# A change to a kernel

A Trainium2 kernel in raw Bass. Each change is traced through the code before it is run; then its result is given, and at the end why.

## The inputs

From the reference program:

~~~python
kernel_name = 'mk_gnn_preln_d4_gnn_r8_034a32'
~~~

The reference program's inputs, by name, type and shape:

~~~text
x: float32 [6250, 128]
src: int32 [100000]
dst: int32 [100000]
edge_attr_64: float32 [100000, 64]
edge_weight: float32 [100000]
edge_weight1: float32 [100000, 1]
L0_gnn_Wf1: float32 [1, 64]
L0_gnn_bf1: float32 [64]
L0_gnn_Wf2: float32 [64, 64]
L0_gnn_bf2: float32 [64]
L0_gnn_Wi1: float32 [128, 128]
L0_gnn_bi1: float32 [128]
L0_gnn_Wi2: float32 [128, 128]
L0_gnn_bi2: float32 [128]
L0_gnn_gamma: float32 [128]
L0_gnn_beta: float32 [128]
L0_gnn_mov_mean: float32 [128]
L0_gnn_mov_var: float32 [128]
L1_gnn_W: float32 [2, 128, 128]
L1_gnn_att_src: float32 [2, 128]
L1_gnn_att_dst: float32 [2, 128]
L1_gnn_bias: float32 [2, 128]
L1_gnn_gamma: float32 [2, 128]
L1_gnn_beta: float32 [2, 128]
L2_gnn_global_state: float32 [64]
L2_gnn_Wm1: float32 [128, 256]
L2_gnn_bm1: float32 [128]
L2_gnn_Wm2: float32 [128, 128]
L2_gnn_bm2: float32 [128]
L2_gnn_Wu1: float32 [128, 320]
L2_gnn_bu1: float32 [128]
L2_gnn_Wu2: float32 [128, 128]
L2_gnn_bu2: float32 [128]
L2_gnn_ln_g: float32 [128]
L2_gnn_ln_b: float32 [128]
L3_gnn_W: float32 [128, 128]
L3_gnn_att_src: float32 [8, 16]
L3_gnn_att_dst: float32 [8, 16]
L3_gnn_bias: float32 [128]
~~~

## The kernel

This version passes the check below. Parts that the changes do not touch are left out, as marked.

~~~python
from contextlib import ExitStack, contextmanager
import concourse.bass as bass
from concourse import mybir
F32 = mybir.dt.float32
I32 = mybir.dt.int32
BF16 = mybir.dt.bfloat16
ALU = mybir.AluOpType
ACT = mybir.ActivationFunctionType
AX = mybir.AxisListType
P = 128
N = 6250
E = 100000
D = 128
EA = 64
NF = 64
NODE_TILES = -(-N // P)
NB2 = NODE_TILES + NODE_TILES % 2
GN = 4
NG = -(-NODE_TILES // GN)
NBP = GN * NG
# ... lines 21 to 25 left out
G = 8
MAX_TILES = (E + NODE_TILES * (P - 1)) // P
# ... lines 28 to 33 stand in the diff
SC = 14
CHUNKS = 7
NO_NODE = 63 * P
# ... lines 37 to 42 stand in the diff
SKIP = 1 << 20
# ... lines 44 to 48 left out
class Steps:
    def __init__(self, eng, sem, start=0):
        self.eng, self.sem, self.start, self.n = eng, sem, start, 0
    def then(self, ins):
        ins.then_inc(self.sem, 1)
        self.n += 1
        self.eng.wait_ge(self.sem, self.start + self.n)
# ... lines 56 to 64 stand in the diff
    def sem(name):
        names[0] += 1
        return nc.alloc_semaphore(name=f"{name}_{names[0]}")
    @contextmanager
    def stage_of_work():
        before = nc.snapshot_sems()
# ... lines 71 to 73 left out
    def dram(name, shape, dt=F32):
        return nc.dram_tensor(name, shape, dt, kind="Internal").ap()
    def sbuf(stack, name, shape, dt=F32):
# ... lines 77 to 84 stand in the diff
    with ctx:
        def sb(name, shape, dt=F32):
            return sbuf(ctx, name, shape, dt)
        bank = [ctx.enter_context(nc.psum_tensor(f"bank{i}", [P, 512], F32)) for i in range(8)]
        iota_row = sb("iota_row", [P, P])
        ident = sb("ident", [P, P])
        ident_b = sb("ident_b", [P, P], BF16)
        zero1 = sb("zero1", [P, 1])
# ... lines 93 to 95 left out
        acc_of_s = sb("acc_of_s", [1, NTP], I32)
        X = sb("X", [P, NBP, D])
        ACC = sb("ACC", [P, NBP, AW])
        H = sb("H", [P, NBP, AW])
        XI = sb("XI", [P, NBP, D])
        Y = sb("Y", [P, NBP, D])
        edge_buf = sb("edge_buf", [P, 2 * G * (AW + RW)])
        rows = [edge_buf[:, h * G * AW:(h + 1) * G * AW].rearrange("p (j w) -> p j w", j=G) for h in range(2)]
# ... lines 104 to 122 left out
        gs_col = sb("gs_col", [64, 1])
# ... lines 124 to 130 stand in the diff
        cu_col = sb("cu_col", [P, 1])
# ... lines 132 to 159 left out
        def setup():
# ... lines 161 to 217 left out
            with stage_of_work():
# ... lines 219 to 243 left out
                with nc.Block() as block:
                    @block.sync
                    def _(sp):
# ... lines 247 to 277 left out
                        sp.dma_start(rec_d.rearrange("(k p j) w -> p k (j w)", p=P, j=G),
# ... lines 279 to 296 stand in the diff
                                                 a["edge_attr_64"][EP * WHOLE:E]).then_inc(attr_in[h], 16)
                                else:
# ... lines 299 to 308 stand in the diff
                        st.then(pool.memset(ident[:, :], 0.0))
# ... lines 310 to 356 left out
                        def scatter(i, h, dmas, columns):
# ... lines 358 to 361 left out
                            for j in range(columns):
                                pool.indirect_dma_start(rec_d, bass.IndirectOffsetOnAxis(ap=ixs[h][:, j:j + 1], axis=0),
# ... lines 364 to 370 stand in the diff
                        scatter(last, 1, 2, SC - unused)
# ... lines 372 to 374 left out
                    def _(pe):
# ... lines 376 to 385 left out
                        for q in range(2):
                            nc.tensor.matmul(bank[q][:, 0:NB2], tri[0:EP, :], count[q], start=True, stop=True)
# ... lines 388 to 394 stand in the diff
                        for n, (w, lo, hi) in enumerate(((wm1, 0, 128), (wm1, 128, 192), (wm1, 192, 256))):
                            nc.tensor.transpose(bank[4][0:hi - lo, n * P:n * P + P], w[:, lo:hi], ident[:, :]).then_inc(wT_ready, 1)
# ... lines 397 to 407 left out
# ... lines 408 to 414 stand in the diff
                            nc.tensor.transpose(bank[q][0:NB2, 0:P], upto[q], ident[:, :]).then_inc(upto_turned, 1)
# ... lines 416 to 422 left out
                    def _(act):
# ... lines 424 to 458 left out
                        def rounds(lo, hi):
                            def body(i, first):
                                for h in range(2):
# ... lines 462 to 467 left out
# ... lines 468 to 474 stand in the diff
                            rounds(c * CR, (c + 1) * CR)
# ... lines 476 to 487 left out
                    def _(dve):
# ... lines 489 to 507 left out
                        def count_round(i, first):
                            for h in range(2):
                                if not first:
                                    dve.wait_ge(loop_a, i * 2 + h - 1)
# ... lines 512 to 518 stand in the diff
                        st.then(v.tensor_scalar(count[1], count[1], 0.5, None, ALU.mult))
# ... lines 520 to 531 left out
# ... lines 532 to 540 stand in the diff
                            st.then(v.tensor_tensor(off[q], ntile[q], bank[q][:, 0:NB2], ALU.add))
# ... lines 542 to 571 left out
                        def slot_rows(c, then):
                            at = bass.ds(c * CH, CH)
                            for q in range(2):
# ... lines 575 to 579 left out
                                then(v.tensor_scalar(ei, ci, 7, G - 1, ALU.logical_shift_right, ALU.bitwise_and))
# ... lines 581 to 591 stand in the diff
                        st.then(v.scalar_tensor_tensor(cosine, wt, CUTOFF, cosine, ALU.is_le, ALU.mult))
                        for h in range(2):
                            dve.wait_ge(tanh_used[h], NF // 2)
                        for q in range(2):
                            at = slice(q * (EC // 2), (q + 1) * (EC // 2))
                            st.then(v.scalar_tensor_tensor(meta[:, at, 3:4], bank[6 + q][0:EP, 0:EC // 2].unsqueeze(2),
# ... lines 598 to 605 stand in the diff
# ... lines 606 to 625 left out
# ... lines 626 to 636 stand in the diff
# ... lines 637 to 662 left out
                    def _(dve):
                        self.dve = dve
                        work(self, nc.vector, Steps(dve, steps).then)
                    if on_pool:
                        @block.gpsimd
                        def _(pool):
                            on_pool(pool, nc.gpsimd, Steps(pool, pool_steps).then)
                            pool.sem_inc(pool_done, 1)
                    @block.scalar
                    def _(act):
                        for n in range(roots):
                            act.wait_ge(asked, n + 1)
                            nc.scalar.activation(var[:, :], var[:, :], ACT.Sqrt, bias=zero1[:, :]).then_inc(done, 1)
# ... lines 676 to 682 left out
        hid = [t[:, 0:GN * P] for t in rows_w]
        stT = [t[:, :, :].rearrange("p j w -> p (j w)")[:, 0:GN * P] for t in recs]
# ... lines 685 to 688 left out
        def take_product(dve, v, then, g, prod, taken, cols, after):
            for q in range(2):
# ... lines 691 to 701 stand in the diff
                    v, then = nc.vector, Steps(dve, steps).then
                    def prepare(g):
                        if before:
                            if normed:
                                dve.wait_ge(norm_done, g + 1)
                            before(v, then, g)
                            dve.sem_inc(ready, 1)
                    def copy(g):
# ... lines 710 to 716 stand in the diff
                        copy(0)
                    for g in range(NG):
                        if g + 2 < NG:
                            prepare(g + 2)
# ... lines 721 to 729 stand in the diff
                        table, rows_out, words = store
                        for g in range(NG):
                            sp.wait_ge(taken, g + 1)
                            sp.dma_start(table[g * GN * P:(g + 1) * GN * P, :].rearrange("(b p) w -> p b w", p=P),
                                         rows_out[:, group(g), 0:words]).then_inc(stored, 16)
                        sp.wait_ge(stored, 16 * NG)
                @block.tensor
                def _(pe):
                    def turn(g):
# ... lines 739 to 744 left out
                        for j in range(GN):
                            ins = nc.tensor.transpose(bank[g % 2][:, j * P:j * P + P], src[:, g * GN + j, 0:D], ident[:, :])
# ... lines 747 to 761 stand in the diff
# ... lines 762 to 782 left out
        def update_product(src, w1, base, w2, before, after):
# ... lines 784 to 792 stand in the diff
                    def prepare(g):
                        before(v, then, g)
                        dve.sem_inc(ready, 1)
# ... lines 796 to 807 stand in the diff
                @block.tensor
                def _(pe):
                    def turn(g):
# ... lines 811 to 815 left out
                        ins.then_inc(turned, 1)
                    def first(g):
# ... lines 818 to 824 stand in the diff
# ... lines 825 to 840 left out
                def _(act):
# ... lines 842 to 846 left out
                    def relu_hid(g):
# ... lines 848 to 854 stand in the diff
# ... lines 855 to 871 left out
                    def prepare(g):
                        before(v, then, g)
                        dve.sem_inc(ready, 1)
# ... lines 875 to 941 left out
        HALVES = ROUNDS * DEEP
        Yflat = Y[:, :, :].rearrange("p b f -> p (b f)")
# ... lines 944 to 949 left out
        adc = sb("adc", [P, NBP * 48], BF16)
        turned_buf = sb("turned_buf", [P, DEEP * G * P // 2])
        words = G * P // 2
        ohbT = [turned_buf[:, q * words:(q + 1) * words].bitcast(BF16) for q in range(DEEP)]
        attrT = [turned_buf[0:EA, h * G * P:(h + 1) * G * P] for h in range(2)]
# ... lines 955 to 960 stand in the diff
            return nc.vector.tensor_tensor(tiles_of_half(oh[h]), bank[4][:, 0:P].unsqueeze(1).to_broadcast([P, G, P]),
                                           loc.to_broadcast([P, G, P]), ALU.is_equal)
        sums = [ACC[:, :, :].rearrange("p b w -> p (b w)"), Hflat]
        def node_tiles(engine, tiles, n, halves=1):
            return nc.values_load_multi_w_load_instructions(
                tiles[0:1, bass.ds(n * G, halves * G)], engines=[engine], min_val=0,
                max_val=(NODE_TILES - 1) * (AW if tiles is not tile_of_d else 1),
                skip_runtime_bounds_check_because="setup cuts them at NODE_TILES - 1")[1]
        def known(n, least):
            return not isinstance(n, int) or n >= least
        class Places:
            def __init__(self, sets, per_bank):
                self.sets, self.per_bank, self.banks = sets, per_bank, -(-G // per_bank)
# ... lines 974 to 980 stand in the diff
            for j in range(G):
                ins = nc.tensor.matmul(places.at(q, j, w), tiles_of_half(onehots)[:, j, :], messages[:, j, 0:w],
                                       start=True, stop=True)
            return ins
        def add_sums(dve, n, q, places, accs, tiles, w, summed, signals, added):
            add_to(dve, n, q, places, accs, node_tiles(mybir.EngineType.DVE, tiles, n), w, summed, signals, added)
        def add_to(dve, n, q, places, accs, at, w, summed, signals, added):
            dve.wait_ge(summed, signals)
            for j in range(G):
                acc = accs[j % len(accs)][:, bass.ds(at[j], w)]
                if j >= len(accs) or known(n, 1):
                    dve.wait_ge(added, n * G + j + 1 - len(accs))
                nc.vector.tensor_tensor(acc, acc, places.at(q, j, w), ALU.add).then_inc(added, 1)
        def ahead(h):
            return (1, 0) if h == 0 else (0, 1)
        def layer0_dst_pass():
# ... lines 997 to 1003 left out
            with nc.Block() as block:
# ... lines 1005 to 1032 left out
                def _(dve):
# ... lines 1034 to 1066 left out
                    def body(i, last):
                        for h in range(2):
                            nh, step = ahead(h)
                            if not (last and h == 1):
# ... lines 1071 to 1077 stand in the diff
                        dve.wait_ge(kept[n], ITERS)
# ... lines 1079 to 1081 left out
                def _(pe):
# ... lines 1083 to 1102 left out
                    def body(i, last):
                        for h in range(2):
                            nh, step = ahead(h)
                            if not (last and h == 1):
# ... lines 1107 to 1113 stand in the diff
                def _(act):
# ... lines 1115 to 1122 left out
                            nc.scalar.copy(ohbT[h][:, at], bank[n][:, :]).then_inc(narrowed, 1)
# ... lines 1124 to 1137 stand in the diff
        def layer0_src_pass():
# ... lines 1139 to 1142 left out
            summed, added, odd_cleared, iota_in_psum = (sem(n) for n in ("summed", "added", "odd_cleared", "iota_in_psum"))
            msg_v = msg_d.rearrange("(k p j) w -> k p (j w)", p=P, j=G)
            places = [XI[:, :, :].rearrange("p b f -> p (b f)"), edge_buf[:, :]]
# ... lines 1146 to 1153 stand in the diff
                    def body(i, first):
# ... lines 1155 to 1161 left out
                    looped(sp, rounds, body)
# ... lines 1163 to 1169 stand in the diff
                                pool.sem_inc(poolt, 1)
# ... lines 1171 to 1179 left out
                    pool.wait_ge(gmax_set, 2)
# ... lines 1181 to 1187 stand in the diff
                            nc.scalar.activation(onehots[q], onehots[q], ACT.Relu, bias=one1[:, :], scale=-1.0) \
                                .then_inc(oh_ready[q], 1)
                    looped(act, rounds, body)
                @block.vector
                def _(dve):
# ... lines 1193 to 1195 left out
# ... lines 1196 to 1221 stand in the diff
# ... lines 1222 to 1231 left out
# ... lines 1232 to 1244 stand in the diff
# ... lines 1245 to 1279 left out
            with nc.Block() as block:
# ... lines 1281 to 1295 left out
                def _(pool):
                    pool.wait_ge(maxed, 1)
                    pool.partition_all_reduce(gmax_all[:, 0:heads], gmax[:, 0:heads], P, bass.bass_isa.ReduceOp.max) \
                        .then_inc(reduced, 1)
                    looped(pool, ROUNDS, lambda r, first: [gather_rows(pool, r, q, first, table, w, pe_done, 2, ix_ready, rows_in)
                                                           for q in range(DEEP)])
                @block.vector
                def _(dve):
# ... lines 1304 to 1307 left out
                    def half(r, q, n):
# ... lines 1309 to 1324 left out
                        if heads > 1:
                            dve.wait_ge(probs, (n + 1) * exps)
                            split = "p j (k c) -> p j k c"
                            nc.vector.tensor_tensor(ring[q][:, :, 0:D].rearrange(split, c=c),
# ... lines 1329 to 1335 stand in the diff
# ... lines 1336 to 1377 left out
        def mlp_pass(table, meanwhile):
# ... lines 1379 to 1384 stand in the diff
                sem(n) for n in ("first_turn", "edge_done", "at_ready", "added_rows", "hid_ready", "summed", "added"))
            rec_v = rec_d.rearrange("(k p j) w -> k p (j w)", p=P, j=G)
            with nc.Block() as block:
                @block.gpsimd
                def _(pool):
                    looped(pool, ROUNDS, lambda r, first: [gather_rows(pool, r, q, first, table, D, summed, 1, ix_ready, rows_in)
# ... lines 1391 to 1396 stand in the diff
                            sp.wait_ge(edge_done, n - 2 if known(n, 4) else 1)
# ... lines 1398 to 1400 left out
                        if known(n, DEEP):
                            sp.wait_ge(summed, n - DEEP + 1)
# ... lines 1403 to 1410 stand in the diff
                        for k in range(2):
                            hv = ring[q][:, 4 * k:4 * k + 4, 0:D]
                            nc.vector.tensor_tensor(hv, hv, bank[2 + k][:, :].rearrange("p (j f) -> p j f", f=D),
# ... lines 1414 to 1424 stand in the diff
# ... lines 1425 to 1444 left out
# ... lines 1445 to 1450 stand in the diff
# ... lines 1451 to 1469 left out
                    def half(r, q, n):
                        if exists(n + 2):
# ... lines 1472 to 1477 stand in the diff
                    each_half(pe, half)
        def gat_product(l, heads, table, normed, before=None):
# ... lines 1480 to 1511 left out
        def scaled(g, f, i):
            for b in range(g * GN, (g + 1) * GN):
                ins = nc.scalar.activation(XI[:, b, :], i[:, b, 0:D], f, bias=shift[:, b:b + 1], scale=var[:, b:b + 1])
# ... lines 1515 to 1527 stand in the diff
                    def _(pe):
                        nc.tensor.transpose(bank[3][0:NBP, 0:P], has_edge[:, :], ident[:, :]).then_inc(flags_in_psum, 1)
                    @block.sync
# ... lines 1531 to 1540 stand in the diff
                        scaled(g, ACT.Identity, t).then_inc(norm_done, 1)
                    act.wait_ge(asked, 1)
                    nc.scalar.activation(var[:, :], var[:, :], ACT.Sqrt, bias=zero1[:, :]).then_inc(done, 1)
# ... lines 1544 to 1610 left out
# ... lines 1611 to 1629 stand in the diff
# ... lines 1630 to 1659 left out
                def _(dve):
                    then = Steps(dve, steps).then
                    weights_of_nodes(nc.vector, then, 8)
                    for n in range(4):
                        finish(dve, nc.vector, then, n)
# ... lines 1665 to 1690 left out
~~~

## The check

Each version is built for the chip and then run in the instruction-level simulator with its race detector on. The run must end, and the outputs must be finite and agree with the reference within bounds. A version can fail by a data race, a semaphore race, a deadlock, NaN or inf, wrong values, a read of memory that it has not written, or a refusal by the build. The simulator fills memory that was never written with NaN and refuses most reads of bytes that still belong to an earlier tile.

## Change 1, to the kernel above

~~~diff
--- before.py
+++ after.py
@@ -28,6 +28,9 @@
 NT = -(-MAX_TILES // (2 * G)) * 2 * G
 ITERS = NT // (2 * G)
 SLOTS = NT * P
+MAX_PAIRS = (E + NODE_TILES * (2 * P - 1)) // (2 * P)
+NTS = -(-MAX_PAIRS // (4 * G)) * 8 * G
+SLOTS_S = NTS * P
 NTP = NT + G
 DEEP = 4
 ROUNDS = ITERS * 2 // DEEP
@@ -37,6 +40,8 @@
 CH = EC // CHUNKS
 CR = CH // (2 * SC)
 RW = 72
+BASE_EVERY = 6
+AHEAD = 4
 R_DLOC, R_SRC, R_POS, R_W, R_SLOC = 64, 65, 66, 67, 68
 AW = D + 8
 MW = 132
@@ -56,9 +61,10 @@
 def later(i):
     return not (isinstance(i, int) and i == 0)
 def looped(eng, n, body):
-    body(0, True)
-    with eng.Fori(1, n) as i:
-        body(i, False)
+    for i in range(n):
+        body(i, i == 0)
+def written_out(n, body):
+    looped(None, n, body)
 def gnn(nc, a, out):
     ctx = ExitStack()
     names = [0]
@@ -77,8 +83,8 @@
         names[0] += 1
         return stack.enter_context(nc.sbuf_tensor(f"{name}_{names[0]}", shape, dt))
     rec_d = dram("edge_records", [SLOTS, RW])
-    flag_d = dram("edge_flags", [NBP, P])
-    msg_d = dram("layer0_messages", [SLOTS, MW])
+    flag_d = dram("edge_flags", [NBP, P], BF16)
+    msg_d = dram("layer0_messages", [SLOTS_S, MW])
     oh_d = dram("onehots", [NT // G, P, G * P])
     turned_d = dram("onehots_turned", [NT // G, P, G * P], BF16)
     tab_d = [dram(f"node_table{i}", [NBP * P, w]) for i, w in enumerate((D + 1, D + 1, D, D + 8))]
@@ -124,7 +130,7 @@
         bm2_col = sb("bm2_col", [P, 1])
         wmaT, wmbT, wmcT = sb("wmaT", [P, D]), sb("wmbT", [64, D]), sb("wmcT", [64, D])
         wmuT, wuaT, wubT, wucT = sb("wmuT", [P, D]), sb("wuaT", [P, D]), sb("wubT", [P, D]), sb("wucT", [64, D])
-        cmu_row = sb("cmu_row", [1, D])
+        cmu_parts = sb("cmu_parts", [3, D], BF16)
         inv_deg, has_edge = sb("inv_deg", [P, NBP]), sb("has_edge", [P, NBP])
         wu2T = sb("wu2T", [P, D])
         cm_row = sb("cm_row", [P, D])
@@ -279,18 +285,18 @@
                                      pad_rec[:, :].unsqueeze(1).to_broadcast([P, NT // G, G * RW])).then_inc(filled, 16)
                         msg_v = msg_d.rearrange("(k p j) w -> p k (j w)", p=P, j=G)
                         scatter_rounds = EC // (2 * SC)
-                        part = -(-(NT // G) // (scatter_rounds - 2))
-                        assert part * (scatter_rounds - 2) == NT // G
+                        part = -(-(NTS // G) // scatter_rounds)
+                        assert part * scatter_rounds == NTS // G
                         def pad_messages(k, n):
                             sp.dma_start(msg_v[:, bass.ds(k, n), :],
                                          pad_msg.unsqueeze(1).to_broadcast([P, n, G * MW])).then_inc(msgs_padded, 16)
                         def body(i, first):
-                            if not isinstance(i, int):
-                                pad_messages(i * part - part, part)
+                            if not first:
+                                pad_messages(i * part, part)
                             for h in range(2):
                                 if not first:
                                     sp.wait_ge(scattered[h], i * (16 * SC))
-                                if h and isinstance(i, int) and i:
+                                if h and i == scatter_rounds - 1:
                                     at = WHOLE - (EC - SC)
                                     sp.dma_start(rec[h][:, 0:at, 0:EA], attr_v[:, EC - SC:WHOLE, :]).then_inc(attr_in[h], 16)
                                     sp.dma_start(rec[h][0:SPILL, at, 0:EA],
@@ -299,10 +305,11 @@
                                     sp.dma_start(rec[h][:, :, 0:EA],
                                                  attr_v[:, bass.ds((2 * i + h) * SC, SC), :]).then_inc(attr_in[h], 16)
                         body(0, True)
-                        with sp.Fori(1, scatter_rounds - 1) as i:
+                        pad_messages(0, part)
+                        for i in range(1, scatter_rounds - 1):
                             body(i, False)
                         body(scatter_rounds - 1, False)
-                        sp.wait_ge(msgs_padded, 16 * (scatter_rounds - 2))
+                        sp.wait_ge(msgs_padded, 16 * scatter_rounds)
                     @block.gpsimd
                     def _(pool):
                         st = Steps(pool, steps_p)
@@ -364,7 +371,7 @@
                                                         rec[h][:, j, :], None, bounds_check=SLOTS - 1, oob_is_err=False) \
                                     .then_inc(scattered[h], 16)
                         last, unused = EC // (2 * SC) - 1, EC - WHOLE - 1
-                        with pool.Fori(0, last) as i:
+                        for i in range(0, last):
                             for h in range(2):
                                 scatter(i, h, 1, SC)
                         scatter(last, 0, 1, SC)
@@ -388,7 +395,7 @@
                             nc.tensor.matmul(bank[2 + q][:, 0:NB2], ones[0:EP, :], count[q], start=True,
                                              stop=True).then_inc(offs_in_psum, 1)
                         body(0, True)
-                        with pe.Fori(1, NF // 2 - 1) as i:
+                        for i in range(1, NF // 2 - 1):
                             body(i, False)
                         body(NF // 2 - 1, False, True)
                         pe.wait_ge(weights_in, 16 * NW)
@@ -408,7 +415,7 @@
                         pe.wait_ge(wT_copied, 1)
                         nc.tensor.matmul(bank[6][:, 0:P], gs_b, wmcT[:, :], start=True, stop=True)
                         nc.tensor.matmul(bank[6][:, P:2 * P], wm2, wubT[:, :], start=True, stop=True)
-                        nc.tensor.matmul(bank[7][0:1, P:2 * P], bm2_col[:, :], wubT[:, :], start=True, stop=True)
+                        nc.tensor.matmul(bank[7][0:3, P:2 * P], bm2_col[:, :].to_broadcast([P, 3]), wubT[:, :], start=True, stop=True)
                         nc.tensor.matmul(bank[7][:, 0:1], wucT[:, :], gs_col[:, :], start=True, stop=True).then_inc(cvec_ready, 1)
                         pe.wait_ge(upto_ready, 1)
                         for q in range(2):
@@ -468,7 +475,7 @@
                                     nc.scalar.copy(ixs[h], row[0][:, bass.ds((2 * i + h) * SC, SC)]).then_inc(meta_in[h], 1)
                             if lo == 0:
                                 body(0, True)
-                            with act.Fori(max(lo, 1), hi) as i:
+                            for i in range(max(lo, 1), hi):
                                 body(i, False)
                         for c in range(CHUNKS - 1):
                             act.wait_ge(chunk_ready, c + 1)
@@ -512,7 +519,7 @@
                                 b = i * 2 + h
                                 v.tensor_scalar(equal[2 * h], key[0], iota_row[0:EP, bass.ds(b, 1)], 0.0,
                                                 ALU.is_equal, ALU.add, accum_out=count[0][:, bass.ds(b, 1)]).then_inc(loop_a, 1)
-                        looped(dve, NB2 // 2, count_round)
+                        written_out(NB2 // 2, count_round)
                         dve.wait_ge(loop_a, NB2)
                         dve.wait_ge(sign_sums, NB2)
                         st.then(v.tensor_tensor(count[1], signs[:, 1:NB2 + 1], signs[:, 0:NB2], ALU.subtract))
@@ -532,9 +539,9 @@
                         dve.sem_inc(filt_ready, 1)
                         dve.wait_ge(offs_in_psum, 2)
                         for q in range(2):
-                            st.then(v.tensor_scalar(ntile_i[q], bank[2 + q][:, 0:NB2], float(P - 1), None, ALU.add))
-                            st.then(v.tensor_single_scalar(ntile_i[q], ntile_i[q], 7, ALU.logical_shift_right))
-                            st.then(v.tensor_copy(ntile[q], ntile_i[q]))
+                            st.then(v.tensor_scalar(ntile_i[q], bank[2 + q][:, 0:NB2], float(P * (q + 1) - 1), None, ALU.add))
+                            st.then(v.tensor_single_scalar(ntile_i[q], ntile_i[q], 7 + q, ALU.logical_shift_right))
+                            st.then(v.tensor_scalar(ntile[q], ntile_i[q], float(q + 1), None, ALU.mult))
                             st.then(v.tensor_tensor_scan(upto[q], ntile[q], ntile[q], 0.0, ALU.add, ALU.bypass))
                             st.then(v.tensor_tensor(ntile[q], upto[q], ntile[q], ALU.subtract))
                             st.then(v.tensor_scalar(ntile[q], ntile[q], float(P), -1.0, ALU.mult, ALU.add))
@@ -581,11 +588,8 @@
                                 then(v.tensor_tensor(r, r, ei, ALU.bitwise_or))
                             then(v.tensor_scalar(meta[:, at, 2:3], row[1][:, at].unsqueeze(2), 0.0, None, ALU.add))
                             dve.sem_inc(chunk_ready, 1)
-                        unroll = 5
-                        assert NB2 // 2 % unroll == 0
-                        looped(dve, NB2 // 2 // unroll,
-                               lambda i, first: [slot_round(i * unroll + k, 0, loop_b, (i * unroll + k) * 12, True)
-                                                 for k in range(unroll)])
+                        for i in range(NB2 // 2):
+                            slot_round(i, 0, loop_b, i * 12, True)
                         dve.wait_ge(slots_s, NB2)
                         dve.wait_ge(cos_ready, 1)
                         st.then(v.tensor_scalar(cosine, cosine, 0.5, 0.5, ALU.mult, ALU.add))
@@ -598,8 +602,8 @@
                                                            bf2_sum[0:EP, 0:1], cosine[:, at].unsqueeze(2), ALU.add, ALU.mult))
                         slot_rows(0, st.then)
                         st.then(v.memset(unread, 0.0))
-                        with dve.Fori(1, CHUNKS) as c:
-                            with dve.Fori(0, NB2 // 2) as i:
+                        for c in range(1, CHUNKS):
+                            for i in range(NB2 // 2):
                                 slot_round(i, c, loop_c, c * (NB2 * 6) + i * 12 - NB2 * 6, False)
                             slot_rows(c, Steps(dve, chunk_steps, c * 13 - 13).then)
                         dve.sem_inc(filter_taken, 1)
@@ -626,11 +630,18 @@
                         dve.wait_ge(cvec_ready, 1)
                         st.then(v.tensor_tensor(cm_row[:, :], bank[6][:, 0:P], vec["L2_gnn_bm1"][0][:, :], ALU.add))
                         st.then(v.tensor_copy(wmuT[:, :], bank[6][:, P:2 * P]))
-                        st.then(v.tensor_copy(cmu_row[:, :], bank[7][0:1, P:2 * P]))
+                        left, chosen, narrow = wm1[0:3, 0:D], wm1[0:3, D:2 * D], wm2[0:3, 0:D // 2].bitcast(BF16)
+                        st.then(v.tensor_copy(left, bank[7][0:3, P:2 * P]))
+                        st.then(v.memset(chosen, 0.0))
+                        for n in range(3):
+                            st.then(v.tensor_copy(narrow, left))
+                            st.then(v.scalar_tensor_tensor(chosen, narrow, ident[0:3, n:n + 1], chosen, ALU.mult, ALU.add))
+                            st.then(v.tensor_tensor(left, left, narrow, ALU.subtract))
+                        st.then(v.tensor_copy(cmu_parts[:, :], chosen))
                         st.then(v.tensor_tensor(cu_col[:, :], bank[7][:, 0:1], bu1_col[:, :], ALU.add))
                         dve.wait_ge(upto_turned, 2)
                         for q in range(2):
-                            st.then(v.tensor_copy(upto_col[q][0:NB2, :], bank[q][0:NB2, 0:1]))
+                            st.then(v.tensor_scalar(upto_col[q][0:NB2, :], bank[q][0:NB2, 0:1], 1.0 / (q + 1), None, ALU.mult))
                             st.then(v.tensor_scalar(reached[0:NB2, :], iota_t[0:NB2, :], upto_col[q][0:NB2, :], None, ALU.is_ge))
                             dve.sem_inc(reached_ready, 1)
                             dve.wait_ge(tiles_counted, 2 * q + 2)
@@ -691,11 +702,12 @@
                 dve.wait_ge(prod, 2 * g + q + 1)
                 after(v, then, g * GN + 2 * q, product_psum(g, q, cols))
             dve.sem_inc(taken, 1)
-        def node_product(src, w, after, before=None, normed=None, cols=D, store=None, second=None):
+        def node_product(src, w, after, before=None, normed=None, cols=D, store=None, keep=None):
             norm_done, ready, turned, turned_sb, prod, taken, steps, stored = (
                 sem(n) for n in ("norm_done", "ready", "turned", "turned_sb", "prod", "taken", "steps", "stored"))
             dve_copies = normed is not None and before is None
-            second_done, second_taken = sem("second_done"), sem("second_taken")
+            def turned_at(g):
+                return stT[g % 2] if keep is None else keep[:, g * GN * P:(g + 1) * GN * P]
             with nc.Block() as block:
                 @block.vector
                 def _(dve):
@@ -710,7 +722,7 @@
                         dve.wait_ge(turned, g + 1)
                         if g >= 2:
                             dve.wait_ge(prod, 2 * (g - 2) + 2)
-                        v.tensor_copy(stT[g % 2][:, :], bank[g % 2][:, :]).then_inc(turned_sb, 1)
+                        v.tensor_copy(turned_at(g), bank[g % 2][:, :]).then_inc(turned_sb, 1)
                     prepare(0)
                     prepare(1)
                     if dve_copies:
@@ -721,9 +733,6 @@
                         if dve_copies and g + 1 < NG:
                             copy(g + 1)
                         take_product(dve, v, then, g, prod, taken, cols, after)
-                        if second:
-                            dve.wait_ge(second_done, g + 1)
-                            second.take(v, g).then_inc(second_taken, 1)
                 if store:
                     @block.sync
                     def _(sp):
@@ -747,15 +756,11 @@
                         ins.then_inc(turned, 1)
                     def last(g):
                         pe.wait_ge(turned_sb, g + 1)
-                        if second:
-                            if g >= 2:
-                                pe.wait_ge(second_taken, g - 1)
-                            second.product(g, stT[g % 2]).then_inc(second_done, 1)
                         if g >= 2:
                             pe.wait_ge(taken, g - 1)
                         for j in range(GN):
                             o = product_psum(g, j // 2, cols)[:, j % 2, :]
-                            ins = nc.tensor.matmul(o, stT[g % 2][:, j * P:j * P + P], w[:, 0:cols], start=True, stop=True)
+                            ins = nc.tensor.matmul(o, turned_at(g)[:, j * P:j * P + P], w[:, 0:cols], start=True, stop=True)
                             if j % 2:
                                 ins.then_inc(prod, 1)
                     turn(0)
@@ -784,9 +789,21 @@
             ready, turned, turned_sb, in_hid, z_ready, hid_ready, prod, taken, steps = (
                 sem(n) for n in ("ready", "turned", "turned_sb", "in_hid", "z_ready", "hid_ready", "prod", "taken", "steps"))
             words = GN * P
+            flags_in = sem("flags_in")
+            def flags_of(g):
+                if g == NG - 1:
+                    return flags_last
+                t, k = (flags_ahead, g) if g < AHEAD else (flags_rest, g - AHEAD)
+                return t[:, k * words:(k + 1) * words]
             def of_group(g):
                 return base[:, g * words:(g + 1) * words]
             with nc.Block() as block:
+                @block.sync
+                def _(sp):
+                    for t, lo, hi in ((flags_rest, AHEAD, NG - 1), (flags_last, NG - 1, NG)):
+                        row = flag_row_v[:, lo * words:hi * words].to_broadcast([3, (hi - lo) * words])
+                        sp.dma_start(t, row).then_inc(flags_in, 16)
+                    sp.wait_ge(flags_in, 32)
                 @block.vector
                 def _(dve):
                     v, then = nc.vector, Steps(dve, steps).then
@@ -796,12 +813,12 @@
                     def add_base(g):
                         dve.wait_ge(in_hid, g + 1)
                         v.tensor_tensor(of_group(g), of_group(g), bank[2 + g % 2][:, :], ALU.add).then_inc(z_ready, 1)
-                    prepare(0)
-                    prepare(1)
+                    for g in range(4):
+                        prepare(g)
                     add_base(0)
                     for g in range(NG):
-                        if g + 2 < NG:
-                            prepare(g + 2)
+                        if g + 4 < NG:
+                            prepare(g + 4)
                         if g + 1 < NG:
                             add_base(g + 1)
                         take_product(dve, v, then, g, prod, taken, D, after)
@@ -818,7 +835,11 @@
                         pe.wait_ge(turned_sb, g + 1)
                         if g >= 2:
                             pe.wait_ge(z_ready, g - 1)
-                        nc.tensor.matmul(bank[2 + g % 2][:, :], w1[:, :], stT[g % 2], start=True, stop=True).then_inc(in_hid, 1)
+                        if g == AHEAD:
+                            pe.wait_ge(flags_in, 32)
+                        o = bank[2 + g % 2][:, :]
+                        nc.tensor.matmul(o, cmu_parts[:, :], flags_of(g), start=True, stop=False)
+                        nc.tensor.matmul(o, w1[:, :], stT[g % 2], start=False, stop=True).then_inc(in_hid, 1)
                     def last(g):
                         pe.wait_ge(hid_ready, g + 1)
                         if g >= 2:
@@ -848,7 +869,7 @@
                         act.wait_ge(z_ready, g + 1)
                         if g >= 2:
                             act.wait_ge(prod, 2 * (g - 2) + 2)
-                        nc.scalar.activation(hid[g % 2], of_group(g), ACT.Relu, bias=zero1[:, :]).then_inc(hid_ready, 1)
+                        nc.scalar.activation(hid[g % 2], of_group(g), ACT.Relu, bias=cu_col[:, 0:1]).then_inc(hid_ready, 1)
                     copy(0)
                     copy(1)
                     relu_hid(0)
@@ -955,6 +976,12 @@
         pk = sb("pk", [P, G, 16])
         poolt, spt = sem("pool_tick"), sem("sync_tick")
         Hflat = H[:, :, :].rearrange("p b w -> p (b w)")
+        update_base = Hflat[:, 0:NBP * P]
+        flags_turned = turned_buf[0:NBP, 0:P // 2].bitcast(BF16)
+        flag_row_v = flag_d.rearrange("(a b) q -> a (b q)", a=1)
+        flags_ahead = adc[0:3, 0:AHEAD * GN * P]
+        flags_rest = turned_buf[0:3, 0:(NG - 1 - AHEAD) * GN * P // 2].bitcast(BF16)
+        flags_last = rows[0][0:3, :, :].rearrange("p j w -> p (j w)")[:, GN * P:GN * P + GN * P // 2].bitcast(BF16)
         def tiles_of_half(t):
             return t.rearrange("p (j n) -> p j n", j=G)
         def onehot(h, loc):
@@ -974,7 +1001,7 @@
             def at(self, q, j, w):
                 b = 8 - self.sets * self.banks + q % self.sets * self.banks + j // self.per_bank
                 return bank[b][:, j % self.per_bank * AW:j % self.per_bank * AW + w]
-        two_sets, one_set = Places(2, 3), Places(1, 2)
+        two_sets, one_set = Places(2, 3), Places(1, 3)
         def sum_tiles(pe, n, q, places, onehots, messages, w, added):
             if known(n, places.sets):
                 pe.wait_ge(added, (n - places.sets + 1) * G)
@@ -1071,7 +1098,7 @@
                                 prepare(i + step, nh)
                             finish(i, h)
                     body(0, False)
-                    with dve.Fori(1, ITERS - 1) as i:
+                    for i in range(1, ITERS - 1):
                         body(i, False)
                     body(ITERS - 1, True)
                     for n in range(2):
@@ -1107,7 +1134,7 @@
                                 turn(i + step, nh)
                             pick(i, h)
                     body(0, False)
-                    with pe.Fori(1, ITERS - 1) as i:
+                    for i in range(1, ITERS - 1):
                         body(i, False)
                     body(ITERS - 1, True)
                 @block.scalar
@@ -1124,14 +1151,14 @@
                     looped(act, ITERS, lambda i, first: [copy_turned(i, h) for h in range(2)])
                 @block.gpsimd
                 def _(pool):
-                    with pool.Fori(0, ITERS) as i:
+                    for i in range(0, ITERS):
                         for h in range(2):
                             pool.wait_ge(scaled[h], i * 4 + 4)
                             pool.sem_inc(poolt, 1)
                             for j in range(G):
                                 pool.indirect_dma_start(
                                     msg_d, bass.IndirectOffsetOnAxis(ap=ixr[h][:, j:j + 1], axis=0),
-                                    rows[h][:, j, 0:MW], None, bounds_check=SLOTS - 1, oob_is_err=False).then_inc(sent[h], 16)
+                                    rows[h][:, j, 0:MW], None, bounds_check=SLOTS_S - 1, oob_is_err=False).then_inc(sent[h], 16)
                     for h in range(2):
                         pool.wait_ge(sent[h], 16 * G * ITERS)
         gmax, gmax_all = sb("gmax", [P, 8]), sb("gmax_all", [P, 8])
@@ -1146,8 +1173,12 @@
             sent_msgs = [t[:, q * G * MW:(q + 1) * G * MW] for t in places for q in range(t.shape[1] // (G * MW))][0:deep]
             by_tile = [m.rearrange("p (j w) -> p j w", w=MW) for m in sent_msgs]
             onehots = [oh[q % oh_deep] for q in range(deep)]
-            rounds = HALVES // deep
-            by_vector = deep - 1
+            rounds = NTS // G // deep
+            by_vector = (oh_deep - 1, deep - 1)
+            others = [q for q in range(deep) if q not in by_vector]
+            pairs = G // 2
+            def pair_at(q, j):
+                return bank[4 + q % 2 * 2 + j // 2][:, j % 2 * AW:j % 2 * AW + D]
             with nc.Block() as block:
                 @block.sync
                 def _(sp):
@@ -1163,7 +1194,7 @@
                 @block.gpsimd
                 def _(pool):
                     def body(i, first):
-                        for q in range(by_vector):
+                        for q in others:
                             n = i * deep + q
                             if known(n, oh_deep):
                                 pool.wait_ge(summed, n - oh_deep + 1)
@@ -1181,7 +1212,7 @@
                 @block.scalar
                 def _(act):
                     def body(i, first):
-                        for q in range(by_vector):
+                        for q in others:
                             act.wait_ge(apart[q], i + 1)
                             nc.scalar.activation(onehots[q], onehots[q], ACT.Abs, bias=zero1[:, :]).then_inc(distance[q], 1)
                             act.wait_ge(distance[q], i + 1)
@@ -1196,26 +1227,44 @@
                     dve.wait_ge(iota_in_psum, 1)
                     def onehot_here(i, q):
                         dve.wait_ge(msg_in[q], i * 16 + 16)
-                        dve.wait_ge(summed, i * deep + q - oh_deep + 1)
+                        if known(i * deep + q, oh_deep):
+                            dve.wait_ge(summed, i * deep + q - oh_deep + 1)
                         nc.vector.tensor_tensor(tiles_of_half(onehots[q]), bank[0][:, 0:P].unsqueeze(1).to_broadcast([P, G, P]),
                                                 by_tile[q][:, :, D:D + 1].to_broadcast([P, G, P]), ALU.is_equal) \
                             .then_inc(oh_ready[q], 1)
+                    def add_pairs(n, q, at):
+                        dve.wait_ge(summed, n + 1)
+                        for j in range(pairs):
+                            acc = sums[j % 2][:, bass.ds(at[j], D)]
+                            if j >= 2 or known(n, 1):
+                                dve.wait_ge(added, n * pairs + j - 1)
+                            nc.vector.tensor_tensor(acc, acc, pair_at(q, j), ALU.add).then_inc(added, 1)
                     def body(i, first):
-                        for pair in range(deep // 2):
-                            n = i * deep + 2 * pair
-                            at = node_tiles(mybir.EngineType.DVE, acc_of_s, n, 2)
-                            for k in range(2):
-                                add_to(dve, n + k, 2 * pair + k, two_sets, sums, at[k * G:k * G + G], D, summed, n + k + 1, added)
-                            if 2 * pair + 1 == by_vector - oh_deep:
-                                onehot_here(i, by_vector)
-                    looped(dve, rounds, body)
+                        for quad in range(2):
+                            n = i * deep + 4 * quad
+                            at = nc.values_load_multi_w_load_instructions(
+                                acc_of_s[0:1, bass.ds(n * pairs, 4 * pairs)], engines=[mybir.EngineType.DVE], min_val=0,
+                                max_val=(NODE_TILES - 1) * AW,
+                                skip_runtime_bounds_check_because="setup cuts them at NODE_TILES - 1")[1]
+                            if not quad:
+                                onehot_here(i, by_vector[0])
+                            for k in range(4):
+                                add_pairs(n + k, 4 * quad + k, at[k * pairs:(k + 1) * pairs])
+                            if not quad:
+                                onehot_here(i, by_vector[1])
+                    written_out(rounds, body)
                 @block.tensor
                 def _(pe):
                     def body(i, first):
                         for q in range(deep):
                             n = i * deep + q
                             pe.wait_ge(oh_ready[q], i + 1)
-                            sum_tiles(pe, n, q, two_sets, onehots[q], by_tile[q], D, added).then_inc(summed, 1)
+                            if known(n, 2):
+                                pe.wait_ge(added, (n - 1) * pairs)
+                            for j in range(G):
+                                ins = nc.tensor.matmul(pair_at(q, j // 2), tiles_of_half(onehots[q])[:, j, :], by_tile[q][:, j, 0:D],
+                                                       start=j % 2 == 0, stop=j % 2 == 1)
+                            ins.then_inc(summed, 1)
                     looped(pe, rounds, body)
         def copy_index(r, q, ix_ready):
             nc.scalar.copy(ixr[q][:, :], src_ix[:, bass.ds((r * DEEP + q) * G, G)]).then_inc(ix_ready[q], 1)
@@ -1232,13 +1281,8 @@
         def by_head(t, heads):
             return t[:, 0:NBP * heads].rearrange("p (b k) -> p b k", k=heads)
         def each_half(eng, body):
-            for q in range(DEEP):
-                body(0, q, q)
-            with eng.Fori(1, ROUNDS - 1) as r:
-                for q in range(DEEP):
-                    body(r, q, r * DEEP + q)
-            for q in range(DEEP):
-                body(ROUNDS - 1, q, (ROUNDS - 1) * DEEP + q)
+            for n in range(HALVES):
+                body(n // DEEP, n % DEEP, n)
         def exists(n):
             return not isinstance(n, int) or n < HALVES
         def gat_pass(table, heads, meanwhile, counted=0):
@@ -1329,7 +1373,8 @@
                                                     ring[q][:, :, 0:D].rearrange(split, c=c),
                                                     weights(q).unsqueeze(3).to_broadcast([P, G, heads, c]),
                                                     ALU.mult).then_inc(msg_ready, 1)
-                    each_half(dve, half)
+                    for n in range(HALVES):
+                        half(n // DEEP, n % DEEP, n)
                     add_sums(dve, HALVES - 1, DEEP - 1, two_sets, sums[0:1], acc_of_d, summed_w, pe_done, HALVES + 1, added)
                 @block.scalar
                 def _(act):
@@ -1379,6 +1424,9 @@
             w = D + 1
             rows_in, ix_ready, ones_in, oh_in = ([sem(f"{n}{q}") for q in range(DEEP)] for n in
                                                  ("rows_in", "ix_ready", "ones_in", "oh_in"))
+            base_done, base_taken, flags_in = sem("base_done"), sem("base_taken"), sem("flags_in")
+            def of_group(g):
+                return update_base[:, g * GN * P:(g + 1) * GN * P]
             rec_in = [sem(f"rec_in{h}") for h in range(2)]
             pe_tick, node_steps = sem("pe_tick"), sem("node_steps")
             first_turn, edge_done, at_ready, added_rows, hid_ready, summed, added = (
@@ -1391,6 +1439,7 @@
                                                            for q in range(DEEP)])
                 @block.sync
                 def _(sp):
+                    sp.dma_start(flags_ahead, flag_row_v[:, 0:AHEAD * GN * P].to_broadcast([3, AHEAD * GN * P])).then_inc(flags_in, 16)
                     def load(r, q, n):
                         h = q % 2
                         if known(n, 2):
@@ -1403,8 +1452,12 @@
                             sp.sem_inc(spt, 1)
                         sp.dma_start(oh[q], oh_d[bass.ds(n, 1)].rearrange("k p w -> (k p) w")).then_inc(oh_in[q], 16)
                     each_half(sp, load)
+                    sp.wait_ge(flags_in, 16)
                 @block.vector
                 def _(dve):
+                    def take_base(g):
+                        dve.wait_ge(base_done, g + 1)
+                        nc.vector.tensor_copy(of_group(g), bank[4][:, :]).then_inc(base_taken, 1)
                     def half(r, q, n):
                         dve.wait_ge(rows_in[q], r * (16 * G) + 16 * G)
                         dve.wait_ge(edge_done, n + 1)
@@ -1414,11 +1467,14 @@
                                                     ALU.add).then_inc(added_rows, 1)
                         if known(n, 1):
                             add_sums(dve, n - 1, q - 1, one_set, sums[0:1], acc_of_d, w, summed, n, added)
+                        if n % BASE_EVERY == 1 and n // BASE_EVERY < NG:
+                            take_base(n // BASE_EVERY)
                     for q in range(DEEP):
                         nc.vector.memset(ring[q][:, :, D:D + 8], 1.0).then_inc(ones_in[q], 1)
                         dve.wait_ge(ones_in[q], 1)
                     meanwhile(nc.vector, Steps(dve, node_steps).then)
-                    each_half(dve, half)
+                    for n in range(HALVES):
+                        half(n // DEEP, n % DEEP, n)
                     add_sums(dve, HALVES - 1, DEEP - 1, one_set, sums[0:1], acc_of_d, w, summed, HALVES, added)
                 @block.scalar
                 def _(act):
@@ -1445,6 +1501,10 @@
                 def _(pe):
                     for q in range(DEEP):
                         pe.wait_ge(ones_in[q], 1)
+                    def base(g):
+                        if g:
+                            pe.wait_ge(base_taken, g)
+                        nc.tensor.matmul(bank[4][:, :], wuaT[:, :], of_group(g), start=True, stop=True).then_inc(base_done, 1)
                     def turn_attr(r, q, n):
                         h = q % 2
                         pe.wait_ge(rec_in[h], r * 32 + q // 2 * 16 + 16)
@@ -1472,6 +1532,8 @@
                             turn_attr(r + (q + 2) // DEEP, (q + 2) % DEEP, n + 2)
                         if exists(n + 1):
                             edge_part(q + 1, n + 1).then_inc(edge_done, 1)
+                        if n % BASE_EVERY == 0 and n // BASE_EVERY < NG:
+                            base(n // BASE_EVERY)
                         pe.wait_ge(oh_in[q], r * 16 + 16)
                         pe.wait_ge(hid_ready, n + 1)
                         sum_tiles(pe, n, q, one_set, oh[q], ring[q], w, added).then_inc(summed, 1)
@@ -1515,13 +1577,9 @@
             return ins
         def relu_norm_x(g):
             return scaled(g, ACT.Relu, X)
-        flat_y, flat_h = (t[:, :, :].rearrange("p b w -> p (b w)") for t in (Y, H))
-        flag_row, flags_turned = flat_y[0:1, 0:NBP * P], turned_buf[0:NBP, 0:P]
-        update_base = flat_h[:, 0:NBP * P]
         def norm_into_x(t, gamma, flags=False):
             norm_done, steps, asked, done = (sem(n) for n in ("norm_done", "steps", "asked", "done"))
-            flags_in_psum, flags_in_sb, flags_out, flags_in = (
-                sem(n) for n in ("flags_in_psum", "flags_in_sb", "flags_out", "flags_in"))
+            flags_in_psum, flags_in_sb, flags_out = (sem(n) for n in ("flags_in_psum", "flags_in_sb", "flags_out"))
             with nc.Block() as block:
                 if flags:
                     @block.tensor
@@ -1531,10 +1589,7 @@
                     def _(sp):
                         sp.wait_ge(flags_in_sb, 1)
                         sp.dma_start(flag_d, flags_turned).then_inc(flags_out, 16)
-                        sp.wait_ge(norm_done, NG)
                         sp.wait_ge(flags_out, 16)
-                        sp.dma_start(flag_row, flag_d.rearrange("(a b) q -> a (b q)", a=1)).then_inc(flags_in, 16)
-                        sp.wait_ge(flags_in, 16)
                 @block.scalar
                 def _(act):
                     for g in range(NG):
@@ -1611,19 +1666,7 @@
         with stage_of_work():
             def after_h(v, then, b, rows_psum):
                 then(v.tensor_tensor(ACC[:, b:b + 2, 0:D], rows_psum, columns(cm_row, 2), ALU.add))
-            class Base:
-                @staticmethod
-                def at(g):
-                    return slice(g * GN * P, (g + 1) * GN * P)
-                @staticmethod
-                def product(g, turned):
-                    o = bank[2 + g % 2][:, :]
-                    nc.tensor.matmul(o, wuaT[:, :], turned, start=True, stop=False)
-                    return nc.tensor.matmul(o, cmu_row[:, :], flag_row[:, Base.at(g)], start=False, stop=True)
-                @staticmethod
-                def take(v, g):
-                    return v.tensor_scalar(update_base[:, Base.at(g)], bank[2 + g % 2][:, :], cu_col[:, 0:1], None, ALU.add)
-            node_product(XI, wmaT, after_h, normed=relu_norm_x, store=(tab_d[2], ACC, D), second=Base)
+            node_product(XI, wmaT, after_h, normed=relu_norm_x, store=(tab_d[2], ACC, D), keep=update_base)
             def beside2(v, then):
                 then(v.memset(ACC[:, :, :], 0.0))
                 add_row(v, then, X, vec["L2_gnn_ln_b"][0])
~~~

### Trace

1. The hunks, in order.
- Constants: pair counts and BASE_EVERY, AHEAD.
- `looped`, and every `Fori`, becomes a Python loop.
- `flag_d` becomes BF16; `msg_d` becomes SLOTS_S rows.
- `cmu_row` becomes `cmu_parts`, [3, D] BF16.
- Message padding is re-split.
- Bank 7 result grows to three rows.
- Source tile counts are rounded to pairs; `upto_col` is halved for q=1.
- Split into three BF16 parts, using `wm1` and `wm2` as scratch.
- `node_product` loses `second` and gains `keep`.
- `update_product` gains a flag DMA, four-deep prepare, a BF16 matmul and bias `cu_col`.
- Flag views over `adc`, `turned_buf` and `rows[0]`; `one_set` becomes Places(1, 3).
- Source pass accumulates pairs in banks 4 to 7.
- `mlp_pass` gains base products in bank 4.
- `norm_into_x` drops the row reload.

2. Sizes. NODE_TILES=49, NB2=50, NG=13, NBP=52. MAX_TILES=829, NT=832, HALVES=104. MAX_PAIRS = 112495//256 = 439, NTS = 14*64 = 896, SLOTS_S = 114688. The most source slots is 439*256 = 112384, which fits. `acc_of_s` has 840 columns and needs 448. Positions stay below SKIP = 1048576 and are exact in fp32.

3. Padding. NTS//G is 112. With 28 scatter rounds (EC=784, consistent with the old assert: 104/26=4), part is 4 and 28*4=112. Chunk 0 is written by `pad_messages(0, part)`, 1 to 26 in the loop, 27 by the last body: 28 DMAs, and the wait is `16 * scatter_rounds`. No message row is left unwritten.

4. Unrolled loops. Do any waits change value? `count_round` waits `i * 2 + h - 1` for every i except the first; `Steps(..., c * 13 - 13)` gives 0, 13 and so on to 65. These match the register form. `each_half` gives n=0..103 with r=n//4, q=n%4, the same order as before. `q - 1` is -1 at q=0, and `q % self.sets` turns that into 1, the right set. Register use: the earlier source body already loaded 16 values in each of four places, more than could stay live, and the new quad also loads 16 at once. The builder's limit itself is not printed.

5. Pair rounding. For q=1: (count + 255) >> 8, times 2. Count 0 gives 0; count 257 gives 4 tiles. Each node tile therefore starts at an even tile. `upto_col` times 0.5 is the exact cumulative pair count, so `is_ge` against the iota yields the node tile per pair. For q=0 the add is 127, the shift 7 and the factors 1: unchanged.

6. Source matmuls. `pair_at(q, j // 2)` reaches bank 4 + 2*(q%2) + (0 or 1), columns 0 or 136. Tile 2j starts, tile 2j+1 accumulates. Could a second start in the same bank lose a sum? The Trainium skill (PSUM) states that `first_mm` clears bits, not data, over the bank. Pair 0 is finished before pair 1 starts, so nothing later accumulates on it.

7. Source waits. PE at n waits `added` (n-1)*4, the adds of n-2, which used the same banks: n=2 waits 4, n=111 waits 440. DVE at n, j waits n*4+j-1; the previous add to `sums[j % 2]` has count n*4+j-1. At n=0 the j=0 and j=1 adds need none, having separate buffers. Correct at first, middle and last.

8. One-hots by DVE. Old `by_vector` was deep-1, and deep=8 suits HALVES//deep=13; oh_deep is taken as 4 (its line is left out, and the old test needs an even number). by_vector is (3, 7). q=3: i=0 has no earlier reader in the block; i=1 waits `summed` 8, whose half 7 used the same buffer. q=7 waits 8i+4, satisfied after the adds of the first quad. SP needs only earlier sums to refill slots. Pool and ACT both use `others`, so `apart` and `distance` match. No cycle forms; rounds=14 covers k=0..111.

9. The split. `left` holds the same fp32 row three times, from a [P, 3] broadcast stationary operand. Each n rounds, selects by `ident[0:3, n:n+1]`, and subtracts. Row n ends with part n, and the final cast is exact. Is the scratch still being read? The transposes of `wm1` and the matmul on `wm2` precede the one carrying `cvec_ready`; the Trainium skill (TensorE) says matmuls complete in program order, and DVE waits `cvec_ready` 1. Definitions of these views are left out; no printed later reader exists.

10. Flags. `flags_turned` is [52, 128] BF16, the shape of `flag_d`; the store is awaited in its block. `flags_ahead` needs 2048 of `adc`'s 2496 columns; it is loaded and awaited in `mlp_pass`. `flags_rest` needs 2048 fp32 words, exactly `turned_buf`; `attrT` shares it only in the previous block. `flags_last` is words 512 to 767 of `rows[0]`; `hid[0]` stops at 511 and `hid[1]` starts at 1088, while `stT` lies in the records. PE waits `flags_in` 32 at g=4, the total of both DMAs, so no partial count satisfies it.

11. Removed `norm_done` wait and `flag_row`. That wait protected Y, which no flag DMA writes now. The row came from `flag_row`; its only printed reader, `Base`, is gone too.

12. Kept turn. `keep` is H columns 0..6655 of 7072. The call has `normed` and no `before`, so DVE makes the copies via `turned_at`; each group is written once and PE waits `turned_sb` g+1. The old base lived in H over the same period.

13. Base in `mlp_pass`. PE issues base(g) at n=6g, last 72; DVE takes it at n=6g+1, last 73. PE waits `base_taken` g before rewriting bank 4; DVE waits `base_done` g+1 before overwriting the group that matmul read. Does anything else use bank 4? Places(1, 3) has three banks, 5 to 7, with 3*136=408 columns each; the old set owned bank 4. DVE's half 6g+1 needs edge and sum counts that PE reaches without the next base, so no deadlock.

14. Update. PE waits `z_ready` g-1 before the first write to bank 2+g%2. The BF16 product starts, the fp32 one accumulates, and `in_hid` fires on the second. DVE adds it into the base; ReLU adds `cu_col`. The sum equals the old one, the bias only moving past the add. Prepares 0 to 3, then 4 to 12, make 13 increments of `ready`; its body is left out, but the printed calls stay on one engine behind its own waits.

15. Weighing. SBUF growth is negative (cmu_parts is 256 bytes against 512). The riskiest new access is DVE rewriting `of_group(g)` in place while PE computes from it, closed by `dve.wait_ge(base_done, g + 1)`; next is the reuse of `wm1` and `wm2`, closed by `cvec_ready`. Remaining doubt lies in left-out aliases and builder limits. The forecast is a pass.

Verdict before the run: it passes the check (chance of passing: 80 in 100).

### Result

The version passed the check. It also gave the right result on a Trainium2 chip.

## Why change 1 passed

A near version failed with a data race:

~~~text
RaceCondition: Single-core race (core 0)
WRITE(Y_13) without proper synchronization with prior op READ(Y_13) which is PE instruction #9103, but this WRITE is only synchronized with PE instructions through #9102.
Prior Instruction I-89979 :  PE Matmult wait:S[z_ready_336]>=11 out=[dt.float32@bank2_set:[[512, 128], [1, 512]]] in=[dt.bfloat16@Y_13_set+10752:[[13312, 3], [1, 512]], dt.bfloat16@cmu_parts_57_set:[[128, 3], [1, 128]]] start_tensor_calc=True stop_tensor_calc=False tile_size=(32, 128) tile_position=(0, 0) 
[cut]
~~~

From that version to this one:

~~~diff
--- before.py
+++ after.py
@@ -792,4 +792,6 @@
             flags_in = sem("flags_in")
             def flags_of(g):
+                if g == NG - 1:
+                    return flags_last
                 t, k = (flags_ahead, g) if g < AHEAD else (flags_rest, g - AHEAD)
                 return t[:, k * words:(k + 1) * words]
@@ -799,7 +801,8 @@
                 @block.sync
                 def _(sp):
-                    rest = flag_row_v[:, AHEAD * words:NG * words]
-                    sp.dma_start(flags_rest, rest.to_broadcast([3, (NG - AHEAD) * words])).then_inc(flags_in, 16)
-                    sp.wait_ge(flags_in, 16)
+                    for t, lo, hi in ((flags_rest, AHEAD, NG - 1), (flags_last, NG - 1, NG)):
+                        row = flag_row_v[:, lo * words:hi * words].to_broadcast([3, (hi - lo) * words])
+                        sp.dma_start(t, row).then_inc(flags_in, 16)
+                    sp.wait_ge(flags_in, 32)
                 @block.vector
                 def _(dve):
@@ -834,5 +837,5 @@
                             pe.wait_ge(z_ready, g - 1)
                         if g == AHEAD:
-                            pe.wait_ge(flags_in, 16)
+                            pe.wait_ge(flags_in, 32)
                         o = bank[2 + g % 2][:, :]
                         nc.tensor.matmul(o, cmu_parts[:, :], flags_of(g), start=True, stop=False)
@@ -978,5 +981,6 @@
         flag_row_v = flag_d.rearrange("(a b) q -> a (b q)", a=1)
         flags_ahead = adc[0:3, 0:AHEAD * GN * P]
-        flags_rest = Yflat[0:3, NBP * P // 2:NBP * P // 2 + (NG - AHEAD) * GN * P // 2].bitcast(BF16)
+        flags_rest = turned_buf[0:3, 0:(NG - 1 - AHEAD) * GN * P // 2].bitcast(BF16)
+        flags_last = rows[0][0:3, :, :].rearrange("p j w -> p (j w)")[:, GN * P:GN * P + GN * P // 2].bitcast(BF16)
         def tiles_of_half(t):
             return t.rearrange("p (j n) -> p j n", j=G)
~~~

The easiest place to break was where the flag rows live while `update_product` runs. The passing lines put groups 4 to 11 in `turned_buf` (8*512/2 = 2048 words, all of it) and group 12 in words 512 to 767 of `rows[0]`, above `hid[0]`. Neither is part of Y. The first four groups lie in `adc`.

The near version held groups 4 to 12 in Y from word 3328. The message names the PE matmul that waits `z_ready` for 11, so g = 12. It reads `Y_13_set+10752` in bfloat16, which is word 5376 = 3328 + 2048, the ninth group of `flags_rest`. Words 5376 to 5631 are blocks 42 and 43 of Y.

The message as printed does not name the writer. It is likely DVE's `after` for g = 10, q = 1 (`g * GN + 2 * q` = 42), which waits `prod` for 22; the callback's body is left out. Its wait covers PE only through #9102, while the read is #9103. Earlier groups lie in lower blocks; group 11, in blocks 40 and 41, is not the read reported.

The rule is the checker's, from the message: a write must be ordered after the earlier read. `return flags_last` and the `turned_buf` view remove the shared bytes instead of adding a wait. The `flags_in` wait for 32 covers both loads.

The trace in hindsight. The forecast was right. Step 10 decided it: its sizes and word ranges recount correctly, and it shows both DMAs complete before g = 4. It did not ask why Y was unfit for flags, and step 15 ranked the base rewrite and the scratch reuse as riskiest instead. Step 14 is false in "its body is left out": `prepare` is printed in `update_product` with `dve.sem_inc(ready, 1)`; only the `before` it calls is not printed. Step 8 took oh_deep as 4, step 9 the views of `wm1` and `wm2`, and step 10 the link from `rows_w` to `rows`, all from left-out lines. The pass shows no fault from these in that run, and settles that the build accepts the unrolled register loads.

To carry over. When data read by PE is moved into a buffer that the same block fills with results group by group, compare the words of the last group read ahead with the blocks written by then, and check which wait orders them.
